# A change to a kernel

A Trainium2 kernel in raw Bass. Each change is traced through the code before it is run; then its result is given, and at the end why.

## The inputs

From the reference program:

~~~python
kernel_name = 'mk_decoder_preln_d1_seqx_r4_18d151'
~~~

The reference program's inputs, by name, type and shape:

~~~text
x: float32 [2, 512, 256]
ctx_512: float32 [2, 1024, 128]
L0_attn_Wq: float32 [256, 256]
L0_attn_Wkv: float32 [128, 256]
L0_attn_Wproj: float32 [256, 256]
L0_xattn_Wq: float32 [256, 1024]
L0_xattn_Wk: float32 [128, 1024]
L0_xattn_Wv: float32 [128, 1024]
L0_xattn_Wo: float32 [1024, 256]
L0_xattn_bo: float32 [256]
L0_ffn_gate_weight: float32 [32, 256]
L0_ffn_e_score_correction_bias: float32 [32]
L0_ffn_experts_gate_up: float32 [32, 256, 256]
L0_ffn_experts_down: float32 [32, 256, 128]
L0_ffn_shared_gate_w: float32 [256, 256]
L0_ffn_shared_up_w: float32 [256, 256]
L0_ffn_shared_down_w: float32 [256, 256]
~~~

## The kernel

This version passes the check below. Parts that the changes do not touch are left out, as marked.

~~~python
from contextlib import ExitStack
import numpy as np
import concourse.bass as bass
from concourse import mybir
ACT = mybir.ActivationFunctionType
ALU = mybir.AluOpType
AX = mybir.AxisListType
F32 = mybir.dt.float32
F32R = mybir.dt.float32r
BF16 = mybir.dt.bfloat16
P = 128
B, T, C = 2, 512, 256
TILES = T // P
NT = B * TILES
KC = C // P
EPS_LN = 1e-5
EPS_NORM = 1e-6
NH, NKV, HD = 16, 4, 16
REP = NH // NKV
QKH = NH + NKV
QKC = QKH * HD
QKV = QKC + NKV * HD
SCALE_A = HD ** -0.5
VW = HD + 1
OSTEP = 32
XH, XD, M, CD = 16, 64, 1024, 128
SCALE_X = XD ** -0.5
PAIRS = XH // 2
UNITS_X = B * PAIRS
QB = T // P
KB = M // P
QKV_X = (KC + 2) * P
WPAIR = QKV_X + C
JOBS = 5
NE, NI, GROUPS, TOP_GROUPS, TOP_K, ROUTE_SCALE, SHARED = 32, 128, 8, 4, 6, 2.5, 2
GS = NE // GROUPS
EXPERTS = NE + SHARED
WEXP = KC * 2 * NI + C
PARTS = 3
NONE, TAKEN = -1e30, 1e30
def mk_decoder(nc, ins, out):
    ctx = ExitStack()
    stage_a = ExitStack()
    with ctx:
        def sb(name, shape, dt, stack=ctx):
            return stack.enter_context(nc.sbuf_tensor(name, shape, dt))
        def sem(name):
            return ctx.enter_context(nc.semaphore(name))
        banks = ctx.enter_context(nc.psum_tensor("banks", [P, 8, 512], F32))
        ident = sb("ident", [P, P], F32)
# ... lines 51 to 63 left out
        def sa(name, shape, dt):
            return sb(name, shape, dt, stage_a)
# ... lines 66 to 71 left out
        cosv = sa("cosv", [P, TILES, HD], F32)
        sinv = sa("sinv", [P, TILES, HD], F32)
        mask = sa("mask", [P, 2, P], F32)
        xh = sa("xh", [P, KC, T], F32R)
        xl = sa("xl", [P, KC, T], F32R)
        qkv = sa("qkv", [P, TILES, QKV], F32)
        sq = sa("sq", [P, TILES, QKC], F32)
        ss = sa("ss", [P, TILES * QKH], F32)
        s0 = sa("s0", [P, TILES * QKH], F32)
        s1 = sa("s1", [P, TILES * QKH], F32)
        rn = sa("rn", [P, TILES * QKH], F32)
        qn = sa("qn", [P, TILES, QKH, HD], F32)
        ra = sa("ra", [P, TILES, QKH, HD], F32)
        rb = sa("rb", [P, TILES, QKH, HD], F32)
        hl = sa("hl", [P, TILES * QKH, 4, HD], F32R)
        qT = sa("qT", [64, NH, T], F32R)
        kT = sa("kT", [64, NKV, T], F32R)
        va = sa("va", [P, TILES, NKV, VW], F32)
        E = sa("E", [P, 2, 2, REP, P], F32)
        y = sa("y", [P, 2, C], F32)
        ri = sa("ri", [P, NH], F32)
        yh = sa("yh", [P, KC, P], F32R)
        yl = sa("yl", [P, KC, P], F32R)
        ctxT = sa("ctxT", [P, B * M], F32)
        stage_a.close()
        stage_b = ExitStack()
        def sx(name, shape, dt):
            return sb(name, shape, dt, stage_b)
# ... lines 100 to 126 left out
        def sf(name, shape, dt):
            return sb(name, shape, dt, stage_f)
# ... lines 129 to 162 left out
        YF_BANK, G_BANK, C_BANK, U_BANK = 0, 4, 6, 7
        S_BANK, PT_BANK, O_BANK, MISC = 0, 4, 6, 7
        Y_BANK, R_BANK = 0, 4
# ... lines 166 to 246 left out
        ones_ok = sem("ones_ok")
# ... lines 248 to 252 left out
        dve_step = sem("dve_step")
# ... lines 254 to 259 left out
        sq_ok = sem("sq_ok")
# ... lines 261 to 266 left out
        kswap_ok = sem("kswap_ok")
        qkT_ps = sem("qkT_ps")
        even_ok = sem("even_ok")
        odd_ok = sem("odd_ok")
        s_ps = sem("s_ps")
        exp_ok = sem("exp_ok")
        mcur_ok = sem("mcur_ok")
        mprev_ok = sem("mprev_ok")
        pv_done = sem("pv_done")
        y_ok = sem("y_ok")
        yT_ps = sem("yT_ps")
        yh_ok = sem("yh_ok")
        yl_ok = sem("yl_ok")
        proj_ps = sem("proj_ps")
        x1_ok = sem("x1_ok")
        out_done = sem("out_done")
        UNITS = TILES * NKV
        def prev_masks(n):
            return max(0, n - NKV)
        block = ctx.enter_context(nc.Block())
        @block.sync
        def _(sp):
            sp.dma_start(x_sb[:], ins["x"].rearrange("b (t p) c -> p (b t) c", p=P)).then_inc(x_in, 16)
            sp.dma_start(wqkv[:], ins["wqkv"].rearrange("(k p) n -> p k n", p=P)).then_inc(wa_in, 16)
            sp.dma_start(wp[:], ins["wp"].rearrange("(k p) n -> p k n", p=P)).then_inc(wa_in, 16)
            sp.dma_start(cosv[:], ins["cosv"].rearrange("(t p) d -> p t d", p=P)).then_inc(const_in, 16)
            sp.dma_start(sinv[:], ins["sinv"].rearrange("(t p) d -> p t d", p=P)).then_inc(const_in, 16)
            sp.dma_start(mask[:], ins["mask"]).then_inc(const_in, 16)
            sp.sem_inc(o_free, 1)
            sp.sem_inc(o_sum, 2)
            sp.sem_inc(y_used, 2)
            sp.sem_inc(nTl2_ok, 2)
            sp.sem_inc(nTl3_ok, 2)
            sp.dma_start(ctxT[:], ins["ctxT"]).then_inc(ctx_in, 16)
            def load_pair(pair):
                sp.dma_start(wraw[:, bass.ds(pair % 2, 1), :].rearrange("p o n -> p (o n)"),
                             ins["wx"][bass.ds(pair, 1)].rearrange("o p n -> p (o n)")).then_inc(wx_in, 16)
            sp.dma_start(wraw[:, 0], ins["wx"][0]).then_inc(wx_in, 16)
            sp.wait_ge(wx_in, 16)
            sp.dma_start(wraw[:, 1], ins["wx"][1]).then_inc(wx_in, 16)
            sp.wait_ge(x1_ok, NT)
            sp.dma_start(bo2[:], ins["bo2"]).then_inc(bo_in, 16)
            with sp.Fori(0, PAIRS - 2) as p:
                sp.wait_ge(wx_used, p + 1)
                sp.wait_ge(wx_in, p * 16 + 32)
                load_pair(p + 2)
            sp.wait_ge(x2_ok, B)
            sp.dma_start(wg[:], ins["wg"].rearrange("(k p) e -> p k e", p=P)).then_inc(gate_in, 16)
            sp.dma_start(ebias[:], ins["ebias"].partition_broadcast(P)).then_inc(gate_in, 16)
            sp.dma_start(sel[:], ins["sel"]).then_inc(gate_in, 16)
            for j in range(2):
                sp.dma_start(wf_raw[:, j], ins["wf"][j]).then_inc(wf_in[j], 16)
            with sp.Fori(1, EXPERTS // 2) as i:
                for j in range(2):
                    sp.wait_ge(wf_ok, i * 2 + j - 1)
                    sp.dma_start(wf_raw[:, j], ins["wf"][bass.ds(i * 2 + j, 1)].rearrange("o p n -> p (o n)"))\
                        .then_inc(wf_in[j], 16)
            o_v = out.rearrange("b (t p) c -> p (b t) c", p=P)
            for r in range(NT // 2):
                sp.wait_ge(y_fin, r + 1)
                sp.dma_start(o_v[:, 2 * r:2 * r + 2], y_out[:, 2 * r:2 * r + 2]).then_inc(out_done, 16)
            sp.wait_ge(out_done, 16 * (NT // 2))
        @block.gpsimd
        def _(pool):
            pool.memset(ident[:], 0.0).then_inc(ident_ok, 1)
            pool.wait_ge(ident_ok, 1)
            pool.affine_select(out=ident[:], in_=ident[:], compare_op=ALU.not_equal, fill=1.0, base=0,
                               pattern=[[-1, P]], channel_multiplier=1).then_inc(ident_ok, 1)
            pool.memset(va[:, :, :, HD:VW], 1.0).then_inc(ones_ok, 1)
            pool.wait_ge(wa_in, 32)
            pool.tensor_copy(wqkv_h[:], wqkv[:]).then_inc(wa_hi, 1)
            pool.tensor_copy(wp_h[:], wp[:]).then_inc(wa_hi, 1)
            pool.wait_ge(wa_hi, 2)
            pool.tensor_tensor(wqkv_l[:], wqkv[:], wqkv_h[:].bitcast(F32), ALU.subtract).then_inc(wa_ok, 1)
            pool.tensor_tensor(wp_l[:], wp[:], wp_h[:].bitcast(F32), ALU.subtract).then_inc(wa_ok, 1)
            pool.wait_ge(ctx_in, 16)
            pool.tensor_copy(ctx_h[:], ctxT[:]).then_inc(ctx_hi, 1)
            pool.wait_ge(ctx_hi, 1)
            pool.tensor_tensor(ctx_l[:], ctxT[:], ctx_h[:].bitcast(F32), ALU.subtract).then_inc(ctx_ok, 1)
            pool.wait_ge(const_in, 48)
            with pool.Fori(0, B) as b:
                pool.wait_ge(qn_ok, b + 1)
                for half in range(2):
                    lo, hi = (0, HD // 2) if half == 0 else (HD // 2, HD)
                    src = slice(HD // 2, HD) if half == 0 else slice(0, HD // 2)
                    pool.tensor_tensor(
                        rb[:, :, :, lo:hi], qn[:, :, :, src],
                        sinv[:, :, lo:hi].unsqueeze(2).broadcast_to([P, TILES, QKH, HD // 2]),
                        ALU.mult).then_inc(rope_b, 1)
                for n in range(UNITS):
                    pool.wait_ge(exp_ok, b * UNITS + n + 1)
                    pool.tensor_tensor(E[:, n % 2, 1], E[:, n % 2, 1],
                                       mask[:, 1, :].unsqueeze(1).broadcast_to([P, REP, P]),
                                       ALU.mult).then_inc(mcur_ok, 1)
            pool.wait_ge(x1_ok, NT)
            pool.memset(ones1[:], 1.0).then_inc(ones_ok, 1)
            psteps = [0]
            def split(h_out, l_out, raw, base, ready, waits):
                for s_, v_ in waits:
                    pool.wait_ge(s_, v_)
                pool.sem_inc(pool_go, 1)
                psteps[0] += 1
                pool.tensor_copy(h_out, raw).then_inc(pool_step, 1)
                pool.wait_ge(pool_step, base + psteps[0])
                pool.sem_inc(pool_go, 1)
                pool.tensor_tensor(l_out, raw, h_out.bitcast(F32), ALU.subtract).then_inc(*ready)
            def raw_w(pair, lo, hi):
                slot = bass.ds(pair % 2, 1) if not isinstance(pair, int) else slice(pair % 2, pair % 2 + 1)
                return wraw[:, slot, lo:hi].rearrange("p o n -> p (o n)")
            QK = (KC + 1) * P
            def split_wqk(pair, base, waits):
                split(wx_h[:, 0:QK], wx_l[:, 0:QK], raw_w(pair, 0, QK), base, (wqk_ok, 1), waits)
            def split_wv(pair, base, waits):
                split(wx_h[:, QK:], wx_l[:, QK:], raw_w(pair, QK, QKV_X), base, (wv_ok, 1), waits)
            def split_wo(pair, base):
                slot = bass.ds(pair, 1) if not isinstance(pair, int) else slice(pair, pair + 1)
                wh, wl = (w[:, slot, :].rearrange("p o n -> p (o n)") for w in (wo_h, wo_l))
                split(wh, wl, raw_w(pair, QKV_X, WPAIR), base, (wo_ok, 1), [])
                pool.wait_ge(wo_ok, pair + 1)
                pool.sem_inc(wx_used, 1)
            def double_q(unit, b):
                pool.wait_ge(qlo_ok, unit + 1)
                pool.sem_inc(pool_go, 1)
                pool.tensor_copy(q_ll[0:64, b, 1], q_ll[64:P, b, 1].bitcast(F32)).then_inc(q_low, 1)
                pool.wait_ge(q_low, unit + 1)
                pool.sem_inc(pool_go, 1)
                pool.tensor_copy(q_ll[64:P, b, 0], q_ll[0:64, b, 0].bitcast(F32)).then_inc(q_ok, 1)
                pool.wait_ge(q_ok, unit + 1)
            def split_v(unit, b, a, base):
                half = v_hl[:, b, 4 * a:4 * a + 4]
                split(half[:, :, :, 0], half[:, :, :, 1], v_raw[:, a].rearrange("p (k h d) -> p k h d", k=4, h=2), base,
                      (v_ok, 1), [(misc_out, unit * JOBS + 4 + a)])
                if a == 1:
                    pool.wait_ge(v_ok, unit * 2 + 2)
# ... lines 401 to 416 left out
            PER_PAIR = 7
# ... lines 418 to 443 left out
            with pool.Fori(0, PAIRS) as i:
                for b in range(B):
                    pool.wait_ge(onh_ok, i * 2 + b + 1)
                    pool.tensor_tensor(on_l[:, b], on[:, b], on_h[:, b].bitcast(F32), ALU.subtract).then_inc(onl_ok, 1)
            pool.wait_ge(x2_ok, B)
            pool.memset(identb[:], 0.0).then_inc(f_const, 1)
# ... lines 450 to 455 left out
            pool.wait_ge(wg_hi, 1)
            pool.tensor_tensor(wg_l[:], wg[:], wg_h[:].bitcast(F32), ALU.subtract).then_inc(wg_ok, 1)
            def split_expert(j, e):
                pool.tensor_copy(wf_h[:, j], wf_raw[:, j]).then_inc(wf_step, 1)
                pool.wait_ge(wf_step, e + 1)
                pool.tensor_tensor(wf_l[:, j], wf_raw[:, j], wf_h[:, j].bitcast(F32), ALU.subtract).then_inc(wf_ok, 1)
            for e in range(2):
                pool.wait_ge(wf_in[e], 16)
# ... lines 464 to 468 left out
                    pool.wait_ge(d_ps, i * 4 + 2 * j - 2)
                    pool.sem_inc(pool_go, 1)
                    split_expert(j, e)
        @block.scalar
        def _(act):
            def copy_yh(act, b, t):
                act.wait_ge(yT_ps, b * TILES + t + 1)
                act.activation(yh[:], banks[:, 2, 0:C].rearrange("p (k n) -> p k n", k=KC), ACT.Copy).then_inc(yh_ok, 1)
            act.wait_ge(var_ok, 1)
            act.activation(sd[:], ve[:], ACT.Sqrt).then_inc(sqrt_ok, 1)
            with act.Fori(0, B) as b:
                def copy_xh(t):
                    act.wait_ge(xT_ps, b * TILES + t + 1)
                    act.activation(xh[:, :, t * P:(t + 1) * P],
                                   banks[:, t % 2, 0:C].rearrange("p (k n) -> p k n", k=KC),
                                   ACT.Copy).then_inc(xh_ok, 1)
                def copy_qkv(t):
                    act.wait_ge(qkv_ps, b * TILES + t + 1)
                    act.activation(qkv[:, t, :], banks[:, 2 + t % 2, 0:QKV], ACT.Copy).then_inc(qkv_ok, 1)
                copy_xh(0)
                copy_xh(1)
                copy_qkv(0)
                copy_xh(2)
                copy_qkv(1)
                copy_xh(3)
                copy_qkv(2)
                copy_qkv(3)
                act.wait_ge(qkv_ok, (b + 1) * TILES)
                act.activation(sq[:], qkv[:, :, 0:QKC], ACT.Square).then_inc(sq_ok, 1)
                act.wait_ge(ones_ok, 1)
                act.activation(va[:, :, :, 0:HD], qkv[:, :, QKC:QKV].rearrange("p t (g d) -> p t g d", g=NKV),
                               ACT.Copy).then_inc(sq_ok, 1)
                act.wait_ge(ss_ok, b + 1)
                act.activation(s0[:], ss[:], ACT.Sqrt).then_inc(s0_ok, 1)
                act.wait_ge(r_ok, b + 1)
                act.activation(hl[:, :, 0:2, :], ra[:].rearrange("p t h d -> p (t h) d").unsqueeze(2)
                               .broadcast_to([P, TILES * QKH, 2, HD]), ACT.Copy).then_inc(hi_ok, 1)
                act.wait_ge(hl_ok, b + 1)
                kr = hl[:].rearrange("p (t h) c d -> p t h c d", t=TILES)[:, :, NH:QKH]
                act.activation(kr[:, :, :, 1, :], kr[:, :, :, 3, :].bitcast(F32), ACT.Copy).then_inc(kswap_ok, 1)
                act.activation(kr[:, :, :, 2, :], kr[:, :, :, 0, :].bitcast(F32), ACT.Copy).then_inc(kswap_ok, 1)
                for t in range(TILES):
                    act.wait_ge(qkT_ps, b * TILES + t + 1)
# ... lines 512 to 514 left out
                    act.activation(kT[:, 0:NKV:2, t * P:(t + 1) * P],
                                   banks[0:64, t % 2, 0:C].rearrange("p (h n) -> p h n", n=P),
                                   ACT.Copy).then_inc(even_ok, 1)
                for n in range(UNITS):
                    t, g = n // NKV, n % NKV
                    act.wait_ge(s_ps, b * UNITS + n + 1)
                    if n >= 2:
                        act.wait_ge(pv_done, b * UNITS + n - 1)
                    k0 = 0 if t else 1
                    r = 4 + 2 * (n % 2)
                    act.activation(E[:, n % 2, k0:2], banks[:, r + k0:r + 2, :].rearrange("p a (h n) -> p a h n", n=P),
                                   ACT.Exp, scale=SCALE_A).then_inc(exp_ok, 1)
                    if g == 1 and t >= 1:
                        copy_yh(act, b, t - 1)
                copy_yh(act, b, TILES - 1)
            act.wait_ge(var2_ok, 1)
            act.activation(sd[:], ve[:], ACT.Sqrt).then_inc(sqrt2_ok, 1)
            def turn_out(i, ps, ok):
                for j in range(2):
                    act.wait_ge(ps, i * 2 + j + 1)
                    act.activation(nT_h[:, :, bass.ds((i * 2 + j) * P, P)],
                                   banks[:, j, 0:C].rearrange("p (k n) -> p k n", k=KC), ACT.Copy).then_inc(ok, 1)
            with act.Fori(0, NT // 2) as i:
                turn_out(i, nT2_ps, nTh2_ok)
            def high_q(unit, b):
                act.wait_ge(misc_ps, unit * JOBS + 1)
                for h in range(2):
                    for rows in (slice(64 * h, 64 * h + 64), slice(64 - 64 * h, P - 64 * h)):
                        act.activation(q_hh[rows, b, h], banks[64 * h:64 * h + 64, MISC], ACT.Copy, scale=SCALE_X)\
                            .then_inc(mh_ok, 1)
            def high_k(unit, b, c):
                act.wait_ge(misc_ps, unit * JOBS + 2 + c)
                for h in range(2):
                    rows = slice(64 * h, 64 * h + 64)
                    act.activation(k_st[rows, b, h, c * 512:c * 512 + 512], banks[rows, MISC], ACT.Copy)\
                        .then_inc(mh_ok, 1)
            def copy_v(unit, a):
                act.wait_ge(misc_ps, unit * JOBS + 4 + a)
                if not (isinstance(unit, int) and unit == 0):
                    act.wait_ge(v_ok, unit * 2 - 1 + a)
                act.activation(v_raw[:, a], banks[:, MISC], ACT.Copy).then_inc(misc_out, 1)
            def exp_x(head, h, q):
                act.wait_ge(max_ok, head * QB + q + 1)
                act.activation(probs[:, h, q], banks[:, S_BANK + 2 * (q % 2):S_BANK + 2 * (q % 2) + 2]
                               .rearrange("p a n -> p (a n)"), ACT.Exp, bias=nmax[:, h * QB + q:h * QB + q + 1],
                               accum_out=sums[:, bass.ds(head * QB + q, 1)]).then_inc(ex_ok, 1)
            def high_p(head, kb):
                act.wait_ge(pT_ps, head * KB + kb + 1)
                act.activation(pT_h[:, kb % 4], banks[:, PT_BANK + kb % 2], ACT.Copy).then_inc(pTh_ok, 1)
            def copy_o(head, h, unit):
                act.wait_ge(o_ps, head + 1)
                rows = slice(64 * h, 64 * h + 64)
                act.activation(o_all[rows, bass.ds(unit, 1), :].rearrange("p o n -> p (o n)"), banks[0:64, O_BANK], ACT.Copy)
                act.wait_ge(o_sum, head + 1)
                act.activation(o_low[rows], banks[64:P, O_BANK], ACT.Copy).then_inc(o_free, 1)
            def half(unit, b, h, jobs, scored):
                head = unit * 2 + h
                for kb in range(KB):
                    high_p(head, kb)
                    if jobs and h == 0 and kb in (1, 3, 5):
                        if kb == 1:
                            high_q(unit + 1, 1 - b)
                        else:
                            high_k(unit + 1, 1 - b, kb // 2 - 1)
                    if jobs and h == 1 and kb in (1, 3):
                        copy_v(unit + 1, kb // 2)
                    if kb % 2 == 1 and scored:
                        exp_x(head + 1, 1 - h, kb // 2)
                copy_o(head, h, unit)
# ... lines 584 to 598 left out
            def spread_sums(unit, b):
                act.activation(rexp[:, b].rearrange("p q (h d) -> p q h d", h=2),
                               rsum[:, bass.ds(unit, 1)].rearrange("p o h q -> p q (o h)").unsqueeze(3)
                               .broadcast_to([P, QB, 2, XD]), ACT.Copy).then_inc(rexp_ok, 1)
# ... lines 603 to 626 left out
            def silu(n, c):
                act.wait_ge(g_ps, n + 1)
                act.activation(sg[:, c], banks[:, G_BANK + c], ACT.Silu).then_inc(sg_ok, 1)
            def high_h(n, c):
                act.wait_ge(hid_ok, n + 1)
                act.activation(hid_h[:, c], hid[:, c], ACT.Copy).then_inc(hh_ok, 1)
# ... lines 633 to 643 left out
            for r in range(2):
                act.activation(yT[:, r], banks[:, YF_BANK + r], ACT.Copy).then_inc(yT_a, 1)
        @block.vector
        def _(dve):
            def add_x1(dve, b, t):
                dve.wait_ge(proj_ps, b * TILES + t + 1)
                xt = x_sb[:, bass.ds(b * TILES + t, 1), :].rearrange("p o c -> p (o c)")
                dve.tensor_tensor(xt, banks[:, 3, 0:C], xt, ALU.add).then_inc(x1_ok, 1)
            steps = [0]
            def step(ins_, base=0):
                steps[0] += 1
                ins_.then_inc(dve_step, 1)
                dve.wait_ge(dve_step, base + steps[0])
# ... lines 657 to 662 left out
            step(last)
            dve.tensor_scalar(ve[:], mv[:, :, 1], EPS_LN, None, ALU.add).then_inc(var_ok, 1)
            dve.wait_ge(sqrt_ok, 1)
            step(dve.reciprocal(sr[:], sd[:]))
            step(dve.tensor_tensor(sr[:], sr[:], ve[:], ALU.mult))
            step(dve.tensor_tensor(sd[:], sd[:], sr[:], ALU.add))
            step(dve.tensor_scalar(sd[:], sd[:], 0.5, None, ALU.mult))
            step(dve.reciprocal(rstd[:], sd[:]))
            first = steps[0]
            PER_BATCH = 13
            with dve.Fori(0, B) as b:
                steps[0] = 0
                base = b * PER_BATCH + first
                def norm_x(t):
                    dve.tensor_scalar(xn[:, t % 2], x_sb[:, bass.ds(b * TILES + t, 1), :].rearrange("p o c -> p (o c)"),
                                      mv[:, bass.ds(b * TILES + t, 1), 0], rstd[:, bass.ds(b * TILES + t, 1)],
                                      ALU.subtract, ALU.mult).then_inc(xn_ok, 1)
                def low_x(t):
                    dve.wait_ge(xh_ok, b * TILES + t + 1)
                    dve.tensor_tensor(xl[:, :, t * P:(t + 1) * P],
                                      banks[:, t % 2, 0:C].rearrange("p (k n) -> p k n", k=KC),
                                      xh[:, :, t * P:(t + 1) * P].bitcast(F32), ALU.subtract).then_inc(xl_ok, 1)
                norm_x(0)
                norm_x(1)
                low_x(0)
                norm_x(2)
                low_x(1)
                norm_x(3)
                low_x(2)
                low_x(3)
                dve.wait_ge(sq_ok, 2 * b + 1)
                dve.tensor_reduce(ss[:], sq[:].rearrange("p t (h d) -> p (t h) d", d=HD), AX.X, ALU.add)\
                    .then_inc(ss_ok, 1)
                dve.wait_ge(s0_ok, b + 1)
                step(dve.tensor_scalar(s1[:], s0[:], 1e-30, None, ALU.max), base)
                step(dve.reciprocal(s1[:], s1[:]), base)
                step(dve.tensor_tensor(s1[:], s1[:], ss[:], ALU.mult), base)
                step(dve.tensor_tensor(s1[:], s1[:], s0[:], ALU.add), base)
                step(dve.tensor_scalar(s1[:], s1[:], 0.5, EPS_NORM, ALU.mult, ALU.add), base)
                step(dve.reciprocal(rn[:], s1[:]), base)
                dve.tensor_tensor(qn[:], qkv[:, :, 0:QKC].rearrange("p t (h d) -> p t h d", d=HD),
                                  rn[:].rearrange("p (t h) -> p t h", t=TILES).unsqueeze(3)
                                  .broadcast_to([P, TILES, QKH, HD]), ALU.mult).then_inc(qn_ok, 1)
                dve.wait_ge(qn_ok, b + 1)
                dve.wait_ge(const_in, 48)
                step(dve.tensor_tensor(ra[:], qn[:], cosv[:].unsqueeze(2).broadcast_to([P, TILES, QKH, HD]),
                                       ALU.mult), base)
                dve.wait_ge(rope_b, 2 * b + 2)
                dve.tensor_tensor(ra[:], ra[:], rb[:], ALU.add).then_inc(r_ok, 1)
                dve.wait_ge(hi_ok, b + 1)
                dve.wait_ge(r_ok, b + 1)
                dve.tensor_tensor(hl[:, :, 2:4, :], ra[:].rearrange("p t h d -> p (t h) d").unsqueeze(2)
                                  .broadcast_to([P, TILES * QKH, 2, HD]),
                                  hl[:, :, 0:2, :].bitcast(F32), ALU.subtract).then_inc(hl_ok, 1)
                for t in range(TILES):
                    dve.wait_ge(qkT_ps, b * TILES + t + 1)
                    dve.tensor_copy(qT[:, 1:NH:2, t * P:(t + 1) * P],
                                    banks[64:128, 4 + 2 * (t % 2):6 + 2 * (t % 2), :]
                                    .rearrange("p a (h n) -> p (a h) n", n=P))
                    dve.tensor_copy(kT[:, 1:NKV:2, t * P:(t + 1) * P],
                                    banks[64:128, t % 2, 0:C].rearrange("p (h n) -> p h n", n=P)).then_inc(odd_ok, 1)
                for n in range(UNITS):
                    t, g = n // NKV, n % NKV
                    if t:
                        dve.wait_ge(exp_ok, b * UNITS + n + 1)
                        dve.tensor_tensor(E[:, n % 2, 0], E[:, n % 2, 0],
                                          mask[:, 0, :].unsqueeze(1).broadcast_to([P, REP, P]),
                                          ALU.mult).then_inc(mprev_ok, 1)
                    if g == 1 and t >= 1:
                        dve.wait_ge(yh_ok, b * TILES + t)
                        dve.tensor_tensor(yl[:], banks[:, 2, 0:C].rearrange("p (k n) -> p k n", k=KC),
                                          yh[:].bitcast(F32), ALU.subtract).then_inc(yl_ok, 1)
                    if g == 2 and t >= 1:
                        add_x1(dve, b, t - 1)
                    if g == NKV - 1:
                        dve.wait_ge(pv_done, b * UNITS + n + 1)
                        o = banks[:, t % 2, :].rearrange("p (h w) -> p h w", w=OSTEP)
                        step(dve.reciprocal(ri[:], o[:, :, HD]), base)
                        dve.tensor_tensor(y[:, t % 2].rearrange("p (h d) -> p h d", d=HD), o[:, :, 0:HD],
                                          ri[:].unsqueeze(2).broadcast_to([P, NH, HD]), ALU.mult).then_inc(y_ok, 1)
                dve.wait_ge(yh_ok, (b + 1) * TILES)
                dve.tensor_tensor(yl[:], banks[:, 2, 0:C].rearrange("p (k n) -> p k n", k=KC),
                                  yh[:].bitcast(F32), ALU.subtract).then_inc(yl_ok, 1)
                add_x1(dve, b, TILES - 1)
                step(dve.memset(ri[:], 0.0), base)
                step(dve.memset(ri[:], 0.0), base)
                assert steps[0] == PER_BATCH, steps
            def spread(done, var_sem, sqrt_sem, base):
                for s_, v_ in done:
                    dve.wait_ge(s_, v_)
                for t in range(NT):
                    last = dve.bn_stats(stats[:, t, :], x_sb[:, t, :])
                step(last, base)
                for t in range(NT):
                    last = dve.bn_aggr(mv[:, t, :], stats[:, t, :])
                step(last, base)
                dve.tensor_scalar(ve[:], mv[:, :, 1], EPS_LN, None, ALU.add).then_inc(var_sem, 1)
                dve.wait_ge(sqrt_sem, 1)
                step(dve.reciprocal(sr[:], sd[:]), base)
                step(dve.tensor_tensor(sr[:], sr[:], ve[:], ALU.mult), base)
                step(dve.tensor_tensor(sd[:], sd[:], sr[:], ALU.add), base)
                step(dve.tensor_scalar(sd[:], sd[:], 0.5, None, ALU.mult), base)
                step(dve.reciprocal(rstd[:], sd[:]), base)
            def norm_turn(i, ok, hi, lo):
                for j in range(2):
                    tt = i * 2 + j
                    dve.tensor_scalar(xn[:, j], x_sb[:, bass.ds(tt, 1), :].rearrange("p o c -> p (o c)"),
                                      mv[:, bass.ds(tt, 1), 0], rstd[:, bass.ds(tt, 1)],
                                      ALU.subtract, ALU.mult).then_inc(ok, 1)
                for j in range(2):
                    tt = i * 2 + j
# ... lines 774 to 798 left out
            def max_x(head, h, q):
                dve.wait_ge(sx_ps, head * QB + q + 1)
                dve.tensor_reduce(nmax[:, h * QB + q:h * QB + q + 1],
                                  banks[:, S_BANK + 2 * (q % 2):S_BANK + 2 * (q % 2) + 2]
                                  .rearrange("p a n -> p (a n)"), AX.X, ALU.max, negate=True).then_inc(max_ok, 1)
            def low_p(head, kb):
                dve.wait_ge(pTh_ok, head * KB + kb + 1)
                dve.tensor_tensor(pT_l[:, kb % 4], banks[:, PT_BANK + kb % 2], pT_h[:, kb % 4].bitcast(F32),
                                  ALU.subtract).then_inc(pTl_ok, 1)
            def half(unit, b, h, jobs, scored, begun):
                head = unit * 2 + h
                for kb in range(KB):
                    if kb in (2, 4, 6) and scored:
                        max_x(head + 1, 1 - h, kb // 2)
                    low_p(head, kb)
                    if jobs and h == 0 and kb in (1, 3, 5):
                        if kb == 1:
                            low_q(unit + 1, 1 - b)
                        else:
                            low_k(unit + 1, 1 - b, kb // 2 - 1)
                if begun:
                    max_x(head + 2, h, 0)
# ... lines 821 to 892 left out
            def weigh_gate(n, c):
                dve.wait_ge(sg_ok, n + 1)
                dve.wait_ge(c_ps, n + 1)
                dve.tensor_tensor(gc[:, c], banks[:, C_BANK], sg[:, c], ALU.mult).then_inc(gc_ok, 1)
            def hidden(n, c):
                dve.wait_ge(u_ps, n + 1)
                dve.wait_ge(gc_ok, n + 1)
                dve.tensor_tensor(hid[:, c], banks[:, U_BANK], gc[:, c], ALU.mult).then_inc(hid_ok, 1)
                dve.wait_ge(hh_ok, n + 1)
                dve.tensor_tensor(hid_l[:, c], hid[:, c], hid_h[:, c].bitcast(F32), ALU.subtract).then_inc(hlo_ok, 1)
# ... lines 903 to 914 left out
        def _(pe):
            pe.wait_ge(ident_ok, 2)
            with pe.Fori(0, B) as b:
                def turn_x(t):
                    pe.wait_ge(xn_ok, b * TILES + t + 1)
                    for k in range(KC):
                        mm = pe.transpose(banks[:, t % 2, k * P:(k + 1) * P], xn[:, t % 2, k * P:(k + 1) * P], ident[:])
                    mm.then_inc(xT_ps, 1)
                def project_qkv(t):
                    pe.wait_ge(xl_ok, b * TILES + t + 1)
                    if t >= 2:
                        pe.wait_ge(qkv_ok, b * TILES + t - 1)
                    three_products(pe, banks[:, 2 + t % 2, 0:QKV],
                                   [(xh[:, k, t * P:(t + 1) * P], xl[:, k, t * P:(t + 1) * P],
                                     wqkv_h[:, k, :], wqkv_l[:, k, :]) for k in range(KC)]).then_inc(qkv_ps, 1)
# ... lines 930 to 957 left out
                def scores(n):
                    t, g = n // NKV, n % NKV
                    for j, kt in ((0, t - 1), (1, t)):
                        if kt >= 0:
                            mm = pe.matmul(banks[:, 4 + 2 * (n % 2) + j, :], kT[:, g, kt * P:(kt + 1) * P],
                                           qT[:, REP * g:REP * (g + 1), t * P:(t + 1) * P], start=True, stop=True)
                    mm.then_inc(s_ps, 1)
                def weigh(n):
                    t, g = n // NKV, n % NKV
                    pe.wait_ge(mcur_ok, b * UNITS + n + 1)
                    if t:
                        pe.wait_ge(mprev_ok, b * (UNITS - NKV) + prev_masks(n) + 1)
                    for r in range(REP):
                        h = REP * g + r
                        for j, kt in ((0, t - 1), (1, t)):
                            if kt >= 0:
                                mm = pe.matmul(banks[:, t % 2, h * OSTEP:h * OSTEP + VW], E[:, n % 2, j, r, :],
                                               va[:, kt, g, :], start=(j == 0 or t == 0), stop=(j == 1))
                    mm.then_inc(pv_done, 1)
                def turn_y(t):
                    pe.wait_ge(y_ok, b * TILES + t + 1)
                    for k in range(KC):
                        mm = pe.transpose(banks[:, 2, k * P:(k + 1) * P], y[:, t % 2, k * P:(k + 1) * P], ident[:])
                    mm.then_inc(yT_ps, 1)
                def project_y(t):
                    pe.wait_ge(yl_ok, b * TILES + t + 1)
                    if t:
                        pe.wait_ge(x1_ok, b * TILES + t)
                    three_products(pe, banks[:, 3, 0:C],
                                   [(yh[:, k, :], yl[:, k, :], wp_h[:, k, :], wp_l[:, k, :]) for k in range(KC)])\
                        .then_inc(proj_ps, 1)
                scores(0)
                for n in range(UNITS):
                    if n + 1 < UNITS:
                        scores(n + 1)
                    weigh(n)
                    if n >= NKV and n % NKV == 0:
                        turn_y(n // NKV - 1)
                    if n >= NKV and n % NKV == 1:
                        project_y(n // NKV - 1)
                turn_y(TILES - 1)
                project_y(TILES - 1)
            pe.wait_ge(x1_ok, NT)
            def turn(i, xn_sem, ps, lo):
                for j in range(2):
                    pe.wait_ge(xn_sem, i * 2 + j + 1)
                    pe.wait_ge(lo, i * 2 + j + 1)
                    for k in range(KC):
                        mm = pe.transpose(banks[:, j, k * P:(k + 1) * P], xn[:, j, k * P:(k + 1) * P], ident[:])
                    mm.then_inc(ps, 1)
            with pe.Fori(0, NT // 2) as i:
                turn(i, xn2_ok, nT2_ps, nTl2_ok)
            def begin(job):
                if not (isinstance(job, int) and job == 0):
                    pe.wait_ge(misc_out, job)
            def pair_cols(block):
                return slice(block * P, (block + 1) * P)
            def q_job(unit, pair, b):
                begin(unit * JOBS)
                pe.wait_ge(wqk_ok, pair + 1)
                src = slice(b * T, (b + 1) * T)
                three_products(pe, banks[:, MISC], [(wx_h[:, pair_cols(k)], wx_l[:, pair_cols(k)], nT_h[:, k, src],
                                                     nT_l[:, k, src]) for k in range(KC)]).then_inc(misc_ps, 1)
            def k_job(unit, b, c):
                begin(unit * JOBS + 1 + c)
                src = slice(b * M + c * 512, b * M + c * 512 + 512)
                wk = pair_cols(KC)
                three_products(pe, banks[:, MISC], [(wx_h[:, wk], wx_l[:, wk], ctx_h[:, src], ctx_l[:, src])])\
                    .then_inc(misc_ps, 1)
# ... lines 1027 to 1047 left out
            def turn_p(head, h, kb):
                if kb == 0:
                    pe.wait_ge(ex_ok, (head + 1) * QB)
                for q in range(QB):
                    mm = pe.transpose(banks[:, PT_BANK + kb % 2, q * P:(q + 1) * P],
                                      probs[:, h, q, kb * P:(kb + 1) * P], ident[:])
                mm.then_inc(pT_ps, 1)
# ... lines 1055 to 1065 left out
            def half(unit, pair, b, h, jobs, scored, begun):
                head = unit * 2 + h
                nb = 1 - b
                def score_next(q):
                    if scored:
                        score(head + 1, unit + h, b if h == 0 else nb, 1 - h, q)
                def job(i):
                    if jobs and h == 0:
                        q_job(unit + 1, pair + b, nb) if i == 0 else k_job(unit + 1, nb, i - 1)
                    if jobs and h == 1 and i < 2:
                        v_job(unit + 1, pair + b, nb, i)
                turn_p(head, h, 0)
                turn_p(head, h, 1)
                for q in range(1, QB):
                    job(q - 1)
                    score_next(q)
                    weigh_x(head, unit, b, h, 2 * q - 2)
                    turn_p(head, h, 2 * q)
                    weigh_x(head, unit, b, h, 2 * q - 1)
                    turn_p(head, h, 2 * q + 1)
                if begun:
                    score(head + 2, unit + 1, nb, h, 0)
                weigh_x(head, unit, b, h, 6)
                weigh_x(head, unit, b, h, 7)
# ... lines 1090 to 1101 left out
                    for h in range(2):
                        half(p * 2 + b, p, b, h, True, True, True)
            for b in range(B):
                for h in range(2):
                    half(UNITS_X - 2 + b, PAIRS - 1, b, h, b == 0, b + h < 2, b == 0)
            pe.wait_ge(wo_ok, PAIRS)
            pe.wait_ge(ones_ok, 2)
            pe.wait_ge(bo_in, 16)
            for c in range(2 * B):
                pe.matmul(banks[:, Y_BANK + c], ones1[:], bo2[:], start=True, stop=False, skip_group_check=True)
            with pe.Fori(0, PAIRS) as i:
                for b in range(B):
                    pe.wait_ge(rexp_ok, i * 2 + b + 1)
# ... lines 1115 to 1159 left out
                def product(bank, off):
                    return three_products(pe, banks[:, bank], [
                        (wf_h[:, j, k * 2 * NI + off:k * 2 * NI + off + NI],
                         wf_l[:, j, k * 2 * NI + off:k * 2 * NI + off + NI],
                         nT_h[:, k, src], nT_l[:, k, src]) for k in range(KC)])
# ... lines 1165 to 1204 left out
def three_products(pe, dst, parts):
    n = len(parts)
    for k, (ah, al, bh, bl) in enumerate(parts):
        pe.matmul(dst, ah, bh, start=(k == 0), stop=False)
        pe.matmul(dst, ah, bl, start=False, stop=False)
        mm = pe.matmul(dst, al, bh, start=False, stop=(k == n - 1))
    return mm
def rope_table():
    theta = (1.0 / 10000.0 ** (np.arange(0, HD, 2, dtype=np.float32) / np.float32(HD))).astype(np.float32)
    freqs = np.outer(np.arange(T, dtype=np.float32), theta).astype(np.float32)
    cos, sin = np.cos(freqs), np.sin(freqs)
    return (np.concatenate([cos, cos], axis=1).astype(np.float32),
            np.concatenate([-sin, sin], axis=1).astype(np.float32))
def band_mask():
    key, query = np.arange(P)[:, None], np.arange(P)[None, :]
    return np.stack([key > query, key <= query], axis=1).astype(np.float32)
def pair_weights(wq, wk, wv, wo):
    q = wq.reshape(KC, P, PAIRS, P).transpose(2, 1, 0, 3).reshape(PAIRS, P, KC * P)
    k = wk.reshape(P, PAIRS, P).transpose(1, 0, 2)
    v = wv.reshape(P, PAIRS, P).transpose(1, 0, 2)
    return np.concatenate([q, k, v, wo.reshape(PAIRS, P, C)], axis=2)
def expert_weights(gate_up, down, sh_gate, sh_up, sh_down):
    g = np.concatenate([gate_up[:, :NI], sh_gate.reshape(SHARED, NI, C)])
    u = np.concatenate([gate_up[:, NI:], sh_up.reshape(SHARED, NI, C)])
    d = np.concatenate([down, sh_down.reshape(C, SHARED, NI).transpose(1, 0, 2)])
    gu = np.concatenate([g, u], axis=1).transpose(0, 2, 1).reshape(EXPERTS, KC, P, 2 * NI).transpose(0, 2, 1, 3)
    return np.concatenate([gu.reshape(EXPERTS, P, KC * 2 * NI), d.transpose(0, 2, 1)], axis=2)
def selectors():
    one = np.equal(np.arange(PARTS * EXPERTS)[:, None] % EXPERTS, np.arange(EXPERTS)[None, :])
    return np.repeat(one, P, axis=1).astype(np.dtype("bfloat16"))
def kernel(**inputs):
# ... lines 1236 to 1256 left out
    ins = {k: nc.dram_tensor(f"{k}_dram", v.shape, mybir.dt.from_np(v.dtype), kind="ExternalInput").ap()
           for k, v in arrays.items()}
    out = nc.dram_tensor("out_dram", (B, T, C), F32, kind="ExternalOutput").ap()
# ... lines 1260 to 1263 left out
~~~

## The check

Each version is built for the chip and then run in the instruction-level simulator with its race detector on. The run must end, and the outputs must be finite and agree with the reference within bounds. A version can fail by a data race, a semaphore race, a deadlock, NaN or inf, wrong values, a read of memory that it has not written, or a refusal by the build. The simulator fills memory that was never written with NaN and refuses most reads of bytes that still belong to an earlier tile. The race detector takes semaphore waits and drains, with what follows from them, as order. Queue order serves between TensorE's matmuls and transposes, except in the row-tile case below; on another engine it does not order a compute instruction's write after an earlier compute instruction's read, whatever the distance. It also counts as data races, when nothing orders them, two engines on one PSUM bank and 32-partition quadrant, reads included; two matmuls from different row tiles of one tiling mode into one bank and quadrant; and two Pool instructions in which different Q7 cores both read or both write the same 16 partitions, the cores being counted from each operand's start partition. A wait on an engine's compute instruction covers its earlier compute instructions. Most reads of SBUF or PSUM bytes last written under another tensor's name are refused, padding included.

## Change 1, to the kernel above

~~~diff
--- before.py
+++ after.py
@@ -21,8 +21,7 @@
 QKC = QKH * HD
 QKV = QKC + NKV * HD
 SCALE_A = HD ** -0.5
-VW = HD + 1
-OSTEP = 32
+GW = REP * HD
 XH, XD, M, CD = 16, 64, 1024, 128
 SCALE_X = XD ** -0.5
 PAIRS = XH // 2
@@ -75,21 +74,19 @@
         xh = sa("xh", [P, KC, T], F32R)
         xl = sa("xl", [P, KC, T], F32R)
         qkv = sa("qkv", [P, TILES, QKV], F32)
-        sq = sa("sq", [P, TILES, QKC], F32)
         ss = sa("ss", [P, TILES * QKH], F32)
         s0 = sa("s0", [P, TILES * QKH], F32)
         s1 = sa("s1", [P, TILES * QKH], F32)
-        rn = sa("rn", [P, TILES * QKH], F32)
         qn = sa("qn", [P, TILES, QKH, HD], F32)
         ra = sa("ra", [P, TILES, QKH, HD], F32)
         rb = sa("rb", [P, TILES, QKH, HD], F32)
         hl = sa("hl", [P, TILES * QKH, 4, HD], F32R)
         qT = sa("qT", [64, NH, T], F32R)
         kT = sa("kT", [64, NKV, T], F32R)
-        va = sa("va", [P, TILES, NKV, VW], F32)
+        va = sa("va", [P, TILES, NKV, REP, 2 * GW], F32)
         E = sa("E", [P, 2, 2, REP, P], F32)
-        y = sa("y", [P, 2, C], F32)
-        ri = sa("ri", [P, NH], F32)
+        y = sa("y", [P, 2, KC, P], F32)
+        ri = sa("ri", [GW, P], F32)
         yh = sa("yh", [P, KC, P], F32R)
         yl = sa("yl", [P, KC, P], F32R)
         ctxT = sa("ctxT", [P, B * M], F32)
@@ -270,19 +267,15 @@
         odd_ok = sem("odd_ok")
         s_ps = sem("s_ps")
         exp_ok = sem("exp_ok")
-        mcur_ok = sem("mcur_ok")
-        mprev_ok = sem("mprev_ok")
+        mask_ok = sem("mask_ok")
         pv_done = sem("pv_done")
         y_ok = sem("y_ok")
-        yT_ps = sem("yT_ps")
         yh_ok = sem("yh_ok")
         yl_ok = sem("yl_ok")
         proj_ps = sem("proj_ps")
         x1_ok = sem("x1_ok")
         out_done = sem("out_done")
         UNITS = TILES * NKV
-        def prev_masks(n):
-            return max(0, n - NKV)
         block = ctx.enter_context(nc.Block())
         @block.sync
         def _(sp):
@@ -332,7 +325,10 @@
             pool.wait_ge(ident_ok, 1)
             pool.affine_select(out=ident[:], in_=ident[:], compare_op=ALU.not_equal, fill=1.0, base=0,
                                pattern=[[-1, P]], channel_multiplier=1).then_inc(ident_ok, 1)
-            pool.memset(va[:, :, :, HD:VW], 1.0).then_inc(ones_ok, 1)
+            pool.memset(va[:], 0.0).then_inc(ones_ok, 1)
+            pool.wait_ge(ones_ok, 1)
+            for r in range(REP):
+                pool.memset(va[:, :, :, r, GW + r * HD:GW + (r + 1) * HD], 1.0).then_inc(ones_ok, 1)
             pool.wait_ge(wa_in, 32)
             pool.tensor_copy(wqkv_h[:], wqkv[:]).then_inc(wa_hi, 1)
             pool.tensor_copy(wp_h[:], wp[:]).then_inc(wa_hi, 1)
@@ -353,11 +349,6 @@
                         rb[:, :, :, lo:hi], qn[:, :, :, src],
                         sinv[:, :, lo:hi].unsqueeze(2).broadcast_to([P, TILES, QKH, HD // 2]),
                         ALU.mult).then_inc(rope_b, 1)
-                for n in range(UNITS):
-                    pool.wait_ge(exp_ok, b * UNITS + n + 1)
-                    pool.tensor_tensor(E[:, n % 2, 1], E[:, n % 2, 1],
-                                       mask[:, 1, :].unsqueeze(1).broadcast_to([P, REP, P]),
-                                       ALU.mult).then_inc(mcur_ok, 1)
             pool.wait_ge(x1_ok, NT)
             pool.memset(ones1[:], 1.0).then_inc(ones_ok, 1)
             psteps = [0]
@@ -472,8 +463,10 @@
         @block.scalar
         def _(act):
             def copy_yh(act, b, t):
-                act.wait_ge(yT_ps, b * TILES + t + 1)
-                act.activation(yh[:], banks[:, 2, 0:C].rearrange("p (k n) -> p k n", k=KC), ACT.Copy).then_inc(yh_ok, 1)
+                act.wait_ge(y_ok, b * UNITS + (t + 1) * NKV)
+                if t:
+                    act.wait_ge(proj_ps, b * TILES + t)
+                act.activation(yh[:], y[:, t % 2], ACT.Copy).then_inc(yh_ok, 1)
             act.wait_ge(var_ok, 1)
             act.activation(sd[:], ve[:], ACT.Sqrt).then_inc(sqrt_ok, 1)
             with act.Fori(0, B) as b:
@@ -494,10 +487,12 @@
                 copy_qkv(2)
                 copy_qkv(3)
                 act.wait_ge(qkv_ok, (b + 1) * TILES)
-                act.activation(sq[:], qkv[:, :, 0:QKC], ACT.Square).then_inc(sq_ok, 1)
-                act.wait_ge(ones_ok, 1)
-                act.activation(va[:, :, :, 0:HD], qkv[:, :, QKC:QKV].rearrange("p t (g d) -> p t g d", g=NKV),
-                               ACT.Copy).then_inc(sq_ok, 1)
+                act.activation(rb[:].rearrange("p t h d -> p t (h d)"), qkv[:, :, 0:QKC], ACT.Square).then_inc(sq_ok, 1)
+                act.wait_ge(ones_ok, REP + 1)
+                for r in range(REP):
+                    last = act.activation(va[:, :, :, r, r * HD:(r + 1) * HD],
+                                          qkv[:, :, QKC:QKV].rearrange("p t (g d) -> p t g d", g=NKV), ACT.Copy)
+                last.then_inc(sq_ok, 1)
                 act.wait_ge(ss_ok, b + 1)
                 act.activation(s0[:], ss[:], ACT.Sqrt).then_inc(s0_ok, 1)
                 act.wait_ge(r_ok, b + 1)
@@ -524,7 +519,7 @@
                     r = 4 + 2 * (n % 2)
                     act.activation(E[:, n % 2, k0:2], banks[:, r + k0:r + 2, :].rearrange("p a (h n) -> p a h n", n=P),
                                    ACT.Exp, scale=SCALE_A).then_inc(exp_ok, 1)
-                    if g == 1 and t >= 1:
+                    if g == 2 and t >= 1:
                         copy_yh(act, b, t - 1)
                 copy_yh(act, b, TILES - 1)
             act.wait_ge(var2_ok, 1)
@@ -669,7 +664,7 @@
             step(dve.tensor_scalar(sd[:], sd[:], 0.5, None, ALU.mult))
             step(dve.reciprocal(rstd[:], sd[:]))
             first = steps[0]
-            PER_BATCH = 13
+            PER_BATCH = 7 + UNITS
             with dve.Fori(0, B) as b:
                 steps[0] = 0
                 base = b * PER_BATCH + first
@@ -691,7 +686,7 @@
                 low_x(2)
                 low_x(3)
                 dve.wait_ge(sq_ok, 2 * b + 1)
-                dve.tensor_reduce(ss[:], sq[:].rearrange("p t (h d) -> p (t h) d", d=HD), AX.X, ALU.add)\
+                dve.tensor_reduce(ss[:], rb[:].rearrange("p t h d -> p (t h) d"), AX.X, ALU.add)\
                     .then_inc(ss_ok, 1)
                 dve.wait_ge(s0_ok, b + 1)
                 step(dve.tensor_scalar(s1[:], s0[:], 1e-30, None, ALU.max), base)
@@ -699,9 +694,9 @@
                 step(dve.tensor_tensor(s1[:], s1[:], ss[:], ALU.mult), base)
                 step(dve.tensor_tensor(s1[:], s1[:], s0[:], ALU.add), base)
                 step(dve.tensor_scalar(s1[:], s1[:], 0.5, EPS_NORM, ALU.mult, ALU.add), base)
-                step(dve.reciprocal(rn[:], s1[:]), base)
+                step(dve.reciprocal(s0[:], s1[:]), base)
                 dve.tensor_tensor(qn[:], qkv[:, :, 0:QKC].rearrange("p t (h d) -> p t h d", d=HD),
-                                  rn[:].rearrange("p (t h) -> p t h", t=TILES).unsqueeze(3)
+                                  s0[:].rearrange("p (t h) -> p t h", t=TILES).unsqueeze(3)
                                   .broadcast_to([P, TILES, QKH, HD]), ALU.mult).then_inc(qn_ok, 1)
                 dve.wait_ge(qn_ok, b + 1)
                 dve.wait_ge(const_in, 48)
@@ -721,31 +716,33 @@
                                     .rearrange("p a (h n) -> p (a h) n", n=P))
                     dve.tensor_copy(kT[:, 1:NKV:2, t * P:(t + 1) * P],
                                     banks[64:128, t % 2, 0:C].rearrange("p (h n) -> p h n", n=P)).then_inc(odd_ok, 1)
+                def mask_unit(n):
+                    k0 = 0 if n // NKV else 1
+                    dve.wait_ge(exp_ok, b * UNITS + n + 1)
+                    dve.tensor_tensor(E[:, n % 2, k0:2], E[:, n % 2, k0:2],
+                                      mask[:, k0:2, :].unsqueeze(2).broadcast_to([P, 2 - k0, REP, P]),
+                                      ALU.mult).then_inc(mask_ok, 1)
+                def norm_y(n):
+                    t, g = n // NKV, n % NKV
+                    dve.wait_ge(pv_done, b * UNITS + n + 1)
+                    step(dve.reciprocal(ri[:], banks[GW:2 * GW, n % 2, 0:P]), base)
+                    dve.tensor_tensor(y[GW * (g % 2):GW * (g % 2) + GW, t % 2, g // 2], banks[0:GW, n % 2, 0:P], ri[:],
+                                      ALU.mult).then_inc(y_ok, 1)
+                def low_y(t):
+                    dve.wait_ge(yh_ok, b * TILES + t + 1)
+                    dve.wait_ge(y_ok, b * UNITS + (t + 1) * NKV)
+                    dve.tensor_tensor(yl[:], y[:, t % 2], yh[:].bitcast(F32), ALU.subtract).then_inc(yl_ok, 1)
+                mask_unit(0)
                 for n in range(UNITS):
-                    t, g = n // NKV, n % NKV
-                    if t:
-                        dve.wait_ge(exp_ok, b * UNITS + n + 1)
-                        dve.tensor_tensor(E[:, n % 2, 0], E[:, n % 2, 0],
-                                          mask[:, 0, :].unsqueeze(1).broadcast_to([P, REP, P]),
-                                          ALU.mult).then_inc(mprev_ok, 1)
-                    if g == 1 and t >= 1:
-                        dve.wait_ge(yh_ok, b * TILES + t)
-                        dve.tensor_tensor(yl[:], banks[:, 2, 0:C].rearrange("p (k n) -> p k n", k=KC),
-                                          yh[:].bitcast(F32), ALU.subtract).then_inc(yl_ok, 1)
-                    if g == 2 and t >= 1:
-                        add_x1(dve, b, t - 1)
-                    if g == NKV - 1:
-                        dve.wait_ge(pv_done, b * UNITS + n + 1)
-                        o = banks[:, t % 2, :].rearrange("p (h w) -> p h w", w=OSTEP)
-                        step(dve.reciprocal(ri[:], o[:, :, HD]), base)
-                        dve.tensor_tensor(y[:, t % 2].rearrange("p (h d) -> p h d", d=HD), o[:, :, 0:HD],
-                                          ri[:].unsqueeze(2).broadcast_to([P, NH, HD]), ALU.mult).then_inc(y_ok, 1)
-                dve.wait_ge(yh_ok, (b + 1) * TILES)
-                dve.tensor_tensor(yl[:], banks[:, 2, 0:C].rearrange("p (k n) -> p k n", k=KC),
-                                  yh[:].bitcast(F32), ALU.subtract).then_inc(yl_ok, 1)
+                    if n + 1 < UNITS:
+                        mask_unit(n + 1)
+                    norm_y(n)
+                    if n >= NKV and n % NKV == 1:
+                        low_y(n // NKV - 1)
+                    if n >= NKV and n % NKV == 3:
+                        add_x1(dve, b, n // NKV - 1)
+                low_y(TILES - 1)
                 add_x1(dve, b, TILES - 1)
-                step(dve.memset(ri[:], 0.0), base)
-                step(dve.memset(ri[:], 0.0), base)
                 assert steps[0] == PER_BATCH, steps
             def spread(done, var_sem, sqrt_sem, base):
                 for s_, v_ in done:
@@ -964,21 +961,15 @@
                     mm.then_inc(s_ps, 1)
                 def weigh(n):
                     t, g = n // NKV, n % NKV
-                    pe.wait_ge(mcur_ok, b * UNITS + n + 1)
-                    if t:
-                        pe.wait_ge(mprev_ok, b * (UNITS - NKV) + prev_masks(n) + 1)
-                    for r in range(REP):
-                        h = REP * g + r
-                        for j, kt in ((0, t - 1), (1, t)):
-                            if kt >= 0:
-                                mm = pe.matmul(banks[:, t % 2, h * OSTEP:h * OSTEP + VW], E[:, n % 2, j, r, :],
-                                               va[:, kt, g, :], start=(j == 0 or t == 0), stop=(j == 1))
+                    pe.wait_ge(mask_ok, b * UNITS + n + 1)
+                    if n >= 2:
+                        pe.wait_ge(y_ok, b * UNITS + n - 1)
+                    tiles = [(j, kt) for j, kt in ((0, t - 1), (1, t)) if kt >= 0]
+                    for j, kt in tiles:
+                        for r in range(REP):
+                            mm = pe.matmul(banks[:, n % 2, 0:P], va[:, kt, g, r], E[:, n % 2, j, r, :],
+                                           start=((j, r) == (tiles[0][0], 0)), stop=((j, r) == (1, REP - 1)))
                     mm.then_inc(pv_done, 1)
-                def turn_y(t):
-                    pe.wait_ge(y_ok, b * TILES + t + 1)
-                    for k in range(KC):
-                        mm = pe.transpose(banks[:, 2, k * P:(k + 1) * P], y[:, t % 2, k * P:(k + 1) * P], ident[:])
-                    mm.then_inc(yT_ps, 1)
                 def project_y(t):
                     pe.wait_ge(yl_ok, b * TILES + t + 1)
                     if t:
@@ -991,11 +982,8 @@
                     if n + 1 < UNITS:
                         scores(n + 1)
                     weigh(n)
-                    if n >= NKV and n % NKV == 0:
-                        turn_y(n // NKV - 1)
-                    if n >= NKV and n % NKV == 1:
+                    if n >= NKV and n % NKV == 2:
                         project_y(n // NKV - 1)
-                turn_y(TILES - 1)
                 project_y(TILES - 1)
             pe.wait_ge(x1_ok, NT)
             def turn(i, xn_sem, ps, lo):
@@ -1105,7 +1093,7 @@
                 for h in range(2):
                     half(UNITS_X - 2 + b, PAIRS - 1, b, h, b == 0, b + h < 2, b == 0)
             pe.wait_ge(wo_ok, PAIRS)
-            pe.wait_ge(ones_ok, 2)
+            pe.wait_ge(ones_ok, REP + 2)
             pe.wait_ge(bo_in, 16)
             for c in range(2 * B):
                 pe.matmul(banks[:, Y_BANK + c], ones1[:], bo2[:], start=True, stop=False, skip_group_check=True)
~~~

### Trace

1. Hunks in order.
 - Constants: VW and OSTEP go, GW = REP*HD = 64 arrives.
 - Buffers: `sq` and `rn` go. `va` becomes [P,4,4,4,128], `y` [P,2,2,128], `ri` [64,128].
 - Semaphores: `mcur_ok`, `mprev_ok` and `yT_ps` go, `mask_ok` arrives.
 - Pool: `va` is zeroed, then four memsets of ones follow (`ones_ok` 1 to 5). The E masking leaves Pool.
 - ScalarE: `copy_yh` reads `y`, Square writes `rb`, four copies fill `va`, and `copy_yh` moves to g == 2.
 - VectorE: PER_BATCH = 7+UNITS, the reduce reads `rb`, the reciprocal goes to `s0`, and `mask_unit`, `norm_y`, `low_y` are new.
 - TensorE: `weigh` takes `va` as stationary into banks 0/1, `turn_y` goes, `project_y` moves to n%4 == 2, and the `ones_ok` wait becomes REP+2.

2. Space. `va` grows from 1088 to 4*4*4*128*4 = 32768 bytes per partition and `ri` from 64 to 512. `sq` returns 5120 and `rn` 320. Net growth is 31680+448-5440 = 26688 bytes. The printed stage A tensors add up to 147392 bytes, but the always-live ones are in lines left out, so no total can be formed.

3. `ones_ok`. The zero memset gives 1, and `pool.wait_ge(ones_ok, 1)` holds back the four ones memsets, which give 5. ScalarE waits for REP+1 = 5 before writing columns r*16 to r*16+16. The `ones1` memset comes after `x1_ok` and gives 6 = REP+2, TensorE's wait. Each value has a single meaning.

4. `va` lifetime. Only the fourth ScalarE copy increments `sq_ok`. Does TensorE see all four? `weigh(0)` waits for `mask_ok` 1, which follows `exp_ok` 1, a later ScalarE instruction that covers the copies. In batch 1 the copies overwrite what `weigh(15)` read. `copy_yh(TILES - 1)` has waited for `y_ok` 16, which follows `pv_done` 16. Closed.

5. `rb` as scratch for the squares. Square in batch 0 is followed by `sq_ok` 1, then the VectorE reduce, then `qn_ok` 1, and only then Pool's writes. In batch 1 Square follows ScalarE's earlier wait for `r_ok` 1, which is after VectorE's `ra + rb`, itself after `rope_b` 2. VectorE waits for `sq_ok` 3 in batch 1, which needs both batch 0 increments plus Square. `s0` as the reciprocal's output: the old value is last read by a stepped add, and the qn multiply precedes the next `ss_ok`. Both are ordered.

6. Arithmetic of `weigh`. The stationary operand is [128 keys, 128 columns] and the moving one is E [128 keys, 128 queries]. For head r, rows 16r to 16r+15 receive V^T E and rows 64+16r to 64+16r+15 the sum; other rows add zero. t = 0 gives four matmuls, start at (1,0), stop at (1,3); t = 1 gives eight, start at (0,0). Channel 64g+16r+d maps to partition 64*(g%2)+16r+d with k = g//2, exactly the slice `norm_y` writes. The layout is right, and `project_y` can use it untransposed.

7. Operands. `reciprocal(ri[:], banks[64:128, ...])` takes 64 partitions of PSUM to SBUF partitions 0 to 63. The multiply has one PSUM input and one SBUF input, so the limit the Trainium skill gives, at most one PSUM tensor input per VectorE instruction, is kept. The mask view for t > 0 is [P,2,4,128] on both sides, and at t = 0 [P,1,4,128].

8. Banks 0/1. `weigh(2)` waits for `y_ok` 1, after `norm_y(0)` read bank 0; `weigh(9)` waits for `y_ok` 8, after `norm_y(7)`; `weigh(15)` for 14. For n = 0 and 1 the earlier kT reads precede `mask_ok` and `exp_ok` on their engines. The next batch's `turn_x` waits for an `xn_ok` issued after `norm_y(15)`. No collision here.

9. E slots. `exp(2)` waits for `pv_done` 1, and `weigh(0)` waited for `mask_ok` 1, so both reader and masker are done. `scores(n+1)` follows `weigh(n-1)`, whose mask wait implies `exp(n-1)` is finished. Ordered.

10. Progress. At n = 5 VectorE has issued `mask_unit(6)` and `norm_y(5)`, then waits for `yh_ok` 1. ScalarE gives that after `exp(6)`, which needs `pv_done` 5 and `scores(6)`; TensorE issues both without help from `low_y`. `project_y(0)` comes after `weigh(6)`, and `add_x1` at n = 7 gets `proj_ps` 1. At the end `copy_yh(3)` needs `proj_ps` 3, from n = 14. Steps: 6+1+16 = 23 = PER_BATCH. No cycle.

11. `yh`, `yl`, `y`. `copy_yh(t)` waits for `proj_ps` t, which follows `yl_ok` t, so the readers of `yh` are finished, and the following `yh_ok` lets `low_y` overwrite `yl`. `y[:, t%2]` is rewritten two tiles later; `low_y(t-2)` waited for `yh_ok`, and the reciprocal's step wait covers `low_y`'s own read. Closed.

12. `ri` has one slot, rewritten in every unit. Does anything order `norm_y(n)`'s reciprocal after `norm_y(n-1)`'s multiply, which reads `ri`? The multiply is not stepped; it only does `.then_inc(y_ok, 1)`. Unit 1:
 - `norm_y(0)` runs the reciprocal, the step wait, then the multiply reading `ri`, `y_ok` 1.
 - `mask_unit(2)` waits for `exp_ok` 3. `exp(2)` waits for `pv_done` 1, i.e. `weigh(0)`, which knows nothing of `y_ok` 1.
 - `norm_y(1)` waits for `pv_done` 2. `weigh(1)` waited for `mask_ok` 2, and `mask_unit(1)` was issued before `norm_y(0)`. `if n >= 2` skips its `y_ok` wait.
 - The reciprocal then writes `ri`. Its step wait comes after the write.
 
13. A middle unit, n = 9: `pv_done` 10 implies `y_ok` 8, which is `norm_y(7)`; the read by `norm_y(8)` needs `y_ok` 9. `mask_unit(9)`, covered by `mask_ok` 10, also precedes `norm_y(8)`. `mask_unit(10)` in between is only issued, not awaited before that reciprocal. At n = 15, `y_ok` 14 is implied and 15 is needed. Units followed by `low_y` are no better: its `y_ok` wait covers only the previous tile. So most units have a VectorE read of `ri` followed by an unordered VectorE write. The check says queue order on such an engine does not order a write after an earlier read, whatever the distance. The former code's reciprocal rewrote `ri` once per tile, after `pv_done` chains that ran through TensorE's `y_ok` wait in `turn_y`; that wait left with the block.

14. Forecast. Layout, accumulation, counts and progress hold. The unordered pair on `ri`, multiply of unit 0 against reciprocal of unit 1, exists on every schedule, because no chain of waits joins them. A data race on `ri` is the expected first failure, with the unformed space total a lesser doubt.

Verdict before the run: it fails with a data race (chance of passing: 6 in 100).

### Result

The version failed with a data race.

~~~text
RaceCondition: Single-core race (core 0)
WRITE(ri) without proper synchronization with prior op READ(ri) which is DVE instruction #53, but this WRITE is only synchronized with DVE instructions through #52.
Prior Instruction I-1593 : DVE TensorTensor wait:S[dve_step]>=R[DVE_tmp_1590] out=[dt.float32@y_set:[[512, 64], [1, 128]]] in=[dt.float32@banks_set:[[4096, 64], [1, 128]], dt.float32@ri_set:[[128, 64], [1, 128]]] op=AluOpType.mult  update:S[y_ok]++1
Current Instruction I-1599 : DVE Reciprocal wait:S[pv_done]>=R[DVE_tmp_1584] out=[dt.float32@ri_set:[[128, 64], [1, 128]]] in=[dt.float32@banks_set+262656:[[4096, 64], [1, 128]]]  update:S[dve_step]++1
~~~

## Trying a fix

Step 12 found it: DVE #53, I-1593, is the multiply of `norm_y` reading `ri`; I-1599 is the next reciprocal, synchronized only through #52, the stepped reciprocal. The repair tried here waits for the previous unit's `y_ok`; between batches `low_y(TILES - 1)` already does.

~~~diff
--- before.py
+++ after.py
@@ -726,4 +726,6 @@
                     t, g = n // NKV, n % NKV
                     dve.wait_ge(pv_done, b * UNITS + n + 1)
+                    if n:
+                        dve.wait_ge(y_ok, b * UNITS + n)
                     step(dve.reciprocal(ri[:], banks[GW:2 * GW, n % 2, 0:P]), base)
                     dve.tensor_tensor(y[GW * (g % 2):GW * (g % 2) + GW, t % 2, g // 2], banks[0:GW, n % 2, 0:P], ri[:],
~~~

Before unit n's reciprocal, b*UNITS+n increments of `y_ok` come from finished multiplies, so the last read of `ri` is ordered before the write. They are all issued earlier by VectorE, so no cycle arises. Step counts and buffers stay unchanged. The remaining risk is a later fault hidden so far, likely in the left-out step bases or where stage B reuses the space. A pass is expected. Chance of passing: 88 in 100.

The patched version passed the check.

The run confirms the wait in `norm_y` as the cure, on an unchanged space total; it was not run on a chip. The forecast's doubt about step bases and stage B guessed at left-out lines. Nothing of the change is undone. Two `ri` slots by n % 2 would be another place, since `weigh(n)` already implies `y_ok` n-1.

## Why change 1 failed

The deciding rule is the check's: queue order on VectorE does not order a write after an earlier read.

On a chip, by the model in the Trainium skill's VectorE page, the reciprocal is held: it reads PSUM from quadrant 2, the last PSUM reader from quadrant 0, so it starts after all earlier Vector instructions finish. By that model only the checker objects. Not run.

The passing kernel was protected by TensorE's `y_ok` wait in `turn_y`.

The trace in hindsight. Steps 12 and 13 decided it, with the same pair as the message. Step 13 has one false clause: "Units followed by `low_y` are no better: its `y_ok` wait covers only the previous tile". That holds for units 5, 9 and 13, but unit 15 is followed by `low_y(3)`, which waits for `b * UNITS + 16`, its own tile, so the batch boundary was ordered. The other counts, 26688 and 147392 bytes and 23 steps among them, recount correctly. Step 2's open space doubt rested on left-out lines; the run reached the simulator and the patched version passed the same check, which settles it for the build. Its pass also agrees with the closings in steps 3 to 11.

To carry over. When a change makes a single-slot scratch tensor be rewritten more often, or deletes a wait that ordered its reuse, check that a wait or a drain before each rewrite, with what follows from it, implies that the immediately preceding read has finished, and look for counts that are one too low.
